# A change to a kernel

A Trainium2 kernel in raw Bass. Each change is traced through the code before it is run; then its result is given, and at the end why.

## The inputs

From the reference program:

~~~python
kernel_name = 'mk_seq_preln_d1_jaxref_r8_93c2b7'
_drawn_inputs = setup_inputs
def setup_inputs(seed: int=0):
    np.random.seed(seed)
    _w = jnp.asarray
    def _L0_attn_setup():
        import jax, jax.numpy as jnp
        import numpy as np
        B, T, D = (2, 256, 128)
        H, DH = (16, 64)
        BASE = 10000.0
        def _rotate_half(u):
            u1, u2 = (u[..., :u.shape[-1] // 2], u[..., u.shape[-1] // 2:])
            return jnp.concatenate((-u2, u1), axis=-1)
        def _rope_cos_sin(seq_len, dim, dtype):
            inv_freq = 1.0 / BASE ** (jnp.arange(0, dim, 2, dtype=jnp.float32) / dim)
            t = jnp.arange(seq_len, dtype=jnp.float32)
            freqs = jnp.einsum('i,j->ij', t, inv_freq)
            emb = jnp.concatenate((freqs, freqs), axis=-1)
            return (emb.astype(dtype), jnp.cos(emb).astype(dtype), jnp.sin(emb).astype(dtype))
        key = jax.random.key(seed)
        k1, k2, k3 = jax.random.split(key, 3)
        x = jax.random.normal(k1, (B, T, D), dtype=jnp.float32)
        qkv_w = jax.random.normal(k2, (3 * H * DH, D), dtype=jnp.float32) * np.sqrt(2.0 / (3 * H * DH))
        out_w = jax.random.normal(k3, (D, H * DH), dtype=jnp.float32) * np.sqrt(2.0 / D)
        return {'x': x, 'qkv_w': qkv_w, 'out_w': out_w}
    _L0_attn_in = _L0_attn_setup()
    def _L0_ffn_setup():
        import jax, jax.numpy as jnp
        import numpy as np
        CAPACITY_FACTOR = 1.25
        key = jax.random.key(seed)
        ks = jax.random.split(key, 6)
        B, S, H, E = (4, 512, 128, 8)
        scale = 1.0 / np.sqrt(H)
        return {'tokens': jax.random.normal(ks[0], (B, S, H), dtype=jnp.float32), 'gate_w': jax.random.normal(ks[1], (E, H), dtype=jnp.float32) * scale, 'w1': jax.random.normal(ks[2], (E, H, H), dtype=jnp.float32) * scale, 'b1': jax.random.normal(ks[3], (E, H), dtype=jnp.float32) * 0.01, 'w2': jax.random.normal(ks[4], (E, H, H), dtype=jnp.float32) * scale, 'b2': jax.random.normal(ks[5], (E, H), dtype=jnp.float32) * 0.01}
    _L0_ffn_in = _L0_ffn_setup()
    _d = {'L0_attn_x': _L0_attn_in['x'], 'L0_attn_qkv_w': _L0_attn_in['qkv_w'], 'L0_attn_out_w': _L0_attn_in['out_w'], 'L0_ffn_gate_w': _L0_ffn_in['gate_w'], 'L0_ffn_w1': _L0_ffn_in['w1'], 'L0_ffn_b1': _L0_ffn_in['b1'], 'L0_ffn_w2': _L0_ffn_in['w2'], 'L0_ffn_b2': _L0_ffn_in['b2']}
    _x0 = _d['L0_attn_x']
    _d['L0_attn_x'] = jax.random.normal(jax.random.fold_in(jax.random.key(seed), 1), (2, 1024, 128), dtype=_x0.dtype)
    del _x0
    return _d
def setup_inputs(seed=0):
    import zlib
    import numpy as np
    out = dict(_drawn_inputs(seed))
    spreads = {}
    factors = {}
    for name, (base, spread) in spreads.items():
        noise = np.random.default_rng([zlib.crc32(name.encode()), seed]).standard_normal(out[name].shape)
        drawn = base * np.exp(spread * noise) if base else spread * noise
        out[name] = jnp.asarray(drawn.astype(out[name].dtype))
    for name, factor in factors.items():
        out[name] = (out[name] * factor).astype(out[name].dtype)
    return out
~~~

## The kernel

This version passes the check below. Parts that the changes do not touch are left out, as marked.

~~~python
from contextlib import ExitStack
import concourse.bass as bass
from concourse import mybir
F32 = mybir.dt.float32
F32R = mybir.dt.float32r
BF16 = mybir.dt.bfloat16
I32 = mybir.dt.int32
ALU = mybir.AluOpType
ACT = mybir.ActivationFunctionType
AX = mybir.AxisListType
P = 128
MASKED = -3.0e38
EPS = 1e-5
UNITS = [(0, 0), (0, 1), (1, 0), (1, 1)]
KT = [4, 8, 4, 8]
# ... lines 16 to 20 left out
X_STEP = 4
J_STEP = 8
def step_order():
# ... lines 24 to 31 left out
    order = []
    for n, (u, ki) in enumerate(events):
        order.append(("T", u, ki))
        order.append(("PV", 1 if n < LAG else 0, *events[n - LAG]))
        ahead = 1 if u == 3 else 0
        if UNITS[u][1] == 1:
            if ki < 4:
                order.append(("S", ahead, (u + 1) % 4, ki))
            if ki == 7:
                order.append(("S", ahead, (u + 2) % 4, 0))
        elif ki < 3:
# ... lines 43 to 48 stand in the diff
    for item in order:
        if item[0] == "S" and item[3] < 3:
            held.append(item)
            continue
        out.append(item)
        if item[0] == "T":
            out += held
            held = []
# ... lines 57 to 62 stand in the diff
def bank_before(item, first, last):
    n, back = SHARED.index(item), 0
    while True:
        n -= 1
        if n < 0:
            if first:
# ... lines 69 to 74 left out
def attention_moe_kernel(nc, x, qkv_wT, out_wT, gate_wT, w1T, b1T, w2T, b2, cos, sin, ident_in, mask_in, lower_in, out):
    N, D = x.shape
    TILES = N // P
    B = 2
    QT = TILES // B
    E = gate_wT.shape[1]
    CAP = int(1.25 * N / E)
    PAIRS = qkv_wT.shape[1] // 384
    HEADS = 2 * PAIRS
    STEPS = 2 * PAIRS
    x_v = x.rearrange("(t p) d -> p t d", p=P)
    out_v = out.rearrange("(t p) d -> p t d", p=P)
    with ExitStack() as ctx:
        def sb(name, shape, dt=F32):
            return ctx.enter_context(nc.sbuf_tensor(name, shape, dt))
        def ps(name, shape, dt=F32):
            return ctx.enter_context(nc.psum_tensor(name, shape, dt))
        def sem(name):
            return ctx.enter_context(nc.semaphore(name))
        y = sb("y", [P, TILES, D])
        w_qkv = sb("w_qkv", [P, PAIRS * 384])
        w_out = sb("w_out", [P, HEADS, D])
        w_gate = sb("w_gate", [P, E])
        cos_s = sb("cos_s", [P, QT, 64])
        sin_s = sb("sin_s", [P, QT, 64])
        ident = sb("ident", [P, P])
        mask_f = sb("mask_f", [P, P])
        mask = sb("mask", [P, P], BF16)
        ident_b = sb("ident_b", [P, P], BF16)
        lower = sb("lower", [P, E, E])
        ones = sb("ones", [P, P])
# ... lines 106 to 112 stand in the diff
        xnT = sb("xnT", [P, N])
        qkv = sb("qkv", [P, QT, 384])
        roped = sb("roped", [P, QT, 256])
        rope_sin = sb("rope_sin", [P, 4, 256])
        qk_pair = sb("qk_pair", [P, 2, 2, 2, 512], F32R)
        q_st = sb("q_st", [P, 2, 2, 1024], F32R)
        k_st = sb("k_st", [P, 2, 2, 2, 1024], F32R)
        v_st = sb("v_st", [P, 2, QT, 2, P], F32R)
        p0 = sb("p0", [P, 1280])
        p1 = sb("p1", [P, 3328])
        pt_hi0 = sb("pt_hi0", [P, 1408], F32R)
        pt_lo0 = sb("pt_lo0", [P, 1408], F32R)
        pt_hi1 = sb("pt_hi1", [P, 3456], F32R)
        pt_lo1 = sb("pt_lo1", [P, 3456], F32R)
        neg_max = sb("neg_max", [P, S_STEP])
# ... lines 128 to 145 stand in the diff
        proj_done = sem("proj_done")
        qkv_ready = sem("qkv_ready")
        rope_part = sem("rope_part")
        rope_ready = sem("rope_ready")
        turned = sem("turned")
        qk_hi_ready = sem("qk_hi_ready")
        qk_ready = sem("qk_ready")
        spread = [sem(f"spread_half{hf}") for hf in range(2)]
# ... lines 154 to 165 left out
        y_added = sem("y_added")
        gate_done = sem("gate_done")
        gate_step = sem("gate_step")
        gate_exp = sem("gate_exp")
        gate_shift = sem("gate_shift")
        count_part = sem("count_part")
        count_done = sem("count_done")
# ... lines 173 to 177 left out
        f_e = sem("f_e")
        f_act = sem("f_act")
        f_step = sem("f_step")
        f_y = sem("f_y")
# ... lines 182 to 203 stand in the diff
        w2_s = qkv[:, 0, 128:256]
        hs = o_t[:, 0, :]
        flag = sb("flag", [P, 1], I32)
        def p_off(c, j):
            return sum((4 * c + i + 1) * P for i in range(j))
        def pt_cols(c, ki):
            start = 0
            for k in range(ki + 1):
                first = max(0, k - 4 * c)
# ... lines 213 to 223 left out
        def s_cols(u, j):
            wide = UNITS[u][1] == 1
            return s_ps[:, j % 2, :] if wide else s_ps[:, j % 2, 512 * (j // 2):512 * (j // 2) + 512]
        def at(per_step, p, b, i):
            return p * (2 * per_step) + (b * per_step + i)
        def run(eng, step):
            for b in range(B):
                step(0, b, b == 0, False)
            with eng.Fori(1, PAIRS - 1) as p:
                for b in range(B):
                    step(p, b, False, False)
            for b in range(B):
                step(PAIRS - 1, b, False, b == 1)
        def skipped(item, first, last):
# ... lines 238 to 256 stand in the diff
                    for k in range(2):
                        sp.wait_ge(qk_ready, at(X_STEP, p, b, 2 * hf + k + 1))
                        for h in range(2):
                            rows = slice(64 * h, 64 * h + 64)
                            for half in (slice(0, 64), slice(64, 128)):
                                if k:
                                    sp.dma_start(k_st[half, b, h, :, cols].bitcast(F32),
                                                 qk_pair[rows, hf, 1, :, :].bitcast(F32)).then_inc(spread[hf], 16)
# ... lines 265 to 277 left out
            with sp.If(kept):
                def load_expert(e):
# ... lines 280 to 282 left out
                    sp.dma_start(b2r, b2[bass.ds(e, 1)]).then_inc(fw_load, 16)
                load_expert(0)
                with sp.Fori(1, E) as e:
                    sp.wait_ge(f_add, e * 4)
                    load_expert(e)
                sp.wait_ge(f_add, 4 * E)
                sp.dma_start(out_v, y[:, :, :]).then_inc(stored, 16)
                sp.wait_ge(stored, 32)
# ... lines 291 to 313 stand in the diff
                                       ALU.mult).then_inc(rope_part, 1)
                    pool.wait_ge(rope_part, at(6, p, b, 3 * hf + 3))
                    pool.tensor_tensor(dst, dst, by_sin, ALU.add).then_inc(rope_ready, 1)
            def values(p, b, reused):
                v = qkv[:, :, 256:384].rearrange("p t (h d) -> p t h d", d=64)
                if reused:
                    pool.wait_ge(pv_done, at(4, p, b - 2, 4))
                dst = v_st[:, b, :, :, :]
                pool.tensor_tensor(dst[:, :, :, 0:64], v, ones[:, 0:1].unsqueeze(2).unsqueeze(3).to_broadcast(
# ... lines 323 to 346 stand in the diff
                    act.wait_ge(v_ready, at(1, p, b, 0))
                act.wait_ge(proj_done, at(J_STEP, p, b, t + 1))
                nc.scalar.activation(qkv[:, t, :], bank(("J", t))[:, 0:384], ACT.Copy).then_inc(qkv_ready, 1)
            def high(p, b, xi, first):
                hf, k = xi // 2, xi % 2
                if not first:
                    act.wait_ge(spread[hf], 16 * at(SPREADS, p, b, 0))
                act.wait_ge(turned, at(X_STEP, p, b, xi + 1))
                nc.scalar.activation(qk_pair[:, hf, k, 0, :], bank(("X", xi)), ACT.Copy,
                                     scale=1.0 if k else 0.125).then_inc(qk_hi_ready, 1)
            def exps(p, b, u, j, early):
                c = UNITS[u][1]
                w = (4 * c + j + 1) * P
                if j == 0 and not early:
                    act.wait_ge(pt_ready, at(T_STEP, p, b, [-8, 0, 4, 12][u]))
                act.wait_ge(max_ready, at(S_STEP, p, b, 4 * u + j + 1))
                o = p_off(c, j)
                nc.scalar.activation(probs[c][:, o:o + w], s_cols(u, j)[:, 0:w], ACT.Exp,
# ... lines 365 to 373 stand in the diff
                        _, u, ki = item
                        c = UNITS[u][1]
                        if ki == 0 and not (first and u < 2):
                            act.wait_ge(pv_done, at(4, p, b, u - 1))
                        act.wait_ge(pt_ready, at(T_STEP, p, b, T_OF[u] + ki + 1))
                        o, w, _, pad = pt_cols(c, ki)
                        nc.scalar.activation(pt_hi[c][:, o + pad:o + w], bank(item)[:, 0:w - pad],
                                             ACT.Copy).then_inc(pt_hi_ready, 1)
                    elif item[0] == "PV":
                        _, d, u, ki = item
                        if ki == KT[u] - 1:
                            if not (first and d == 0 and u < 2):
                                act.wait_ge(y_done, at(4, p, b - d, u - 1))
                            act.wait_ge(pv_done, at(4, p, b - d, u + 1))
                            nc.scalar.activation(o_t[:, u % 2, :], o_ps[:, :], ACT.Copy).then_inc(o_ready, 1)
                    elif item[0] == "S":
                        _, d, u, j = item
                        exps(p, b + d, u, j, first and d == 0 and u < 2)
                    elif item[0] == "J":
# ... lines 393 to 414 stand in the diff
                with act.Fori(0, E) as e:
                    act.wait_ge(fw_load, e * 64 + 64)
                    for g in range(4):
                        act.wait_ge(f_h, e * 4 + (g + 1))
                        nc.scalar.activation(z_s, o_ps[:, :], ACT.Identity, bias=b1c).then_inc(f_z, 1)
                        act.wait_ge(f_z, e * 4 + (g + 1))
                        nc.scalar.activation(e_s, z_s, ACT.Exp, scale=-1.0).then_inc(f_e, 1)
# ... lines 422 to 446 stand in the diff
                link[0] += 1
                dve.wait_ge(gate_step, link[0])
            def low(p, b, xi):
                hf, k = xi // 2, xi % 2
                dve.wait_ge(qk_hi_ready, at(X_STEP, p, b, xi + 1))
                nc.vector.scalar_tensor_tensor(out=qk_pair[:, hf, k, 1, :], in0=bank(("X", xi)),
                                               scalar=1.0 if k else 0.125, in1=qk_pair[:, hf, k, 0, :],
                                               op0=ALU.mult, op1=ALU.subtract).then_inc(qk_ready, 1)
# ... lines 455 to 459 left out
            def add_y(p, b, u, item):
                c = UNITS[u][1]
                dve.wait_ge(probs_ready, at(S_STEP, p, b, 4 * u + 4))
                nc.vector.reciprocal(inv_sum[:, u, :], row_sum[:, u, :]).then_inc(inv_ready, 1)
                dve.wait_ge(inv_ready, at(4, p, b, u + 1))
                dve.wait_ge(y_done, at(4, p, b, u + 1))
                for j in range(4):
                    rows = y[:, QT * (b % 2) + 4 * c + j, :]
                    ins = nc.vector.scalar_tensor_tensor(out=rows, in0=bank(item)[:, j * P:(j + 1) * P],
                                                         scalar=inv_sum[:, u, j:j + 1], in1=rows,
# ... lines 470 to 476 stand in the diff
                        _, u, ki = item
                        c = UNITS[u][1]
                        o, w, _, pad = pt_cols(c, ki)
                        dve.wait_ge(pt_hi_ready, at(T_STEP, p, b, T_OF[u] + ki + 1))
                        nc.vector.tensor_tensor(pt_lo[c][:, o + pad:o + w], bank(item)[:, 0:w - pad],
                                                pt_hi[c][:, o + pad:o + w], ALU.subtract).then_inc(pt_split, 1)
                    elif item[0] == "S":
                        maxes(p, b + item[1], item[2], item[3])
                    elif item[0] == "Y":
                        if not (first and item[1] == 0 and item[2] == 0):
                            dve.wait_ge(y_added, at(4, p, b - item[1], item[2]))
# ... lines 488 to 504 stand in the diff
            run(dve, step)
# ... lines 506 to 540 stand in the diff
                        dve.wait_ge(f_e, e * 4 + (g + 1))
                        nc.vector.tensor_scalar(e_s, e_s, 1.0, None, ALU.add).then_inc(f_step, 1)
                        dve.wait_ge(f_step, e * 8 + (2 * g + 1))
                        nc.vector.reciprocal(e_s, e_s).then_inc(f_step, 1)
                        dve.wait_ge(f_step, e * 8 + (2 * g + 2))
                        nc.vector.tensor_tensor(hs, z_s, e_s, ALU.mult).then_inc(f_act, 1)
                        dve.wait_ge(f_we, e + 1)
                        dve.wait_ge(f_y, e * 4 + (g + 1))
                        for j in range(4):
                            rows = y[:, 4 * g + j, :]
                            ins = nc.vector.scalar_tensor_tensor(out=rows, in0=m_ps[:, j * P:(j + 1) * P],
                                                                 scalar=we[:, 4 * g + j:4 * g + j + 1], in1=rows,
                                                                 op0=ALU.mult, op1=ALU.add)
                        ins.then_inc(f_add, 1)
                        dve.wait_ge(f_add, e * 4 + (g + 1))
# ... lines 556 to 569 stand in the diff
                elif item[0] == "J":
                    pe.wait_ge(qkv_ready, at(J_STEP, p, b, item[1] + 1))
                elif item[0] == "X":
                    pe.wait_ge(qk_ready, at(X_STEP, p, b, item[1] + 1))
                else:
                    pe.wait_ge(y_added, at(4, p, b, item[2] + 1))
# ... lines 576 to 582 stand in the diff
                taken(p, b - back + own, was)
            def project(p, b, t):
                w = w_qkv[:, bass.ds(p * 384, 384)] if b < 2 else w_qkv[:, bass.ds(p * 384 + 384, 384)]
                col = (QT * (b % 2) + t) * P
                nc.tensor.matmul(bank(("J", t))[:, 0:384], xnT[:, col:col + P], w, start=True, stop=True).then_inc(proj_done, 1)
            def turn(p, b, xi):
                hf, k = xi // 2, xi % 2
                pe.wait_ge(rope_ready, at(2, p, b, hf + 1))
                for t in range(4):
                    src = roped[:, 4 * hf + t, k * P:(k + 1) * P]
                    mm = nc.tensor.transpose(bank(("X", xi))[:, t * P:(t + 1) * P], src, ident[:, :])
                mm.then_inc(turned, 1)
            def scores(p, b, u, j, early):
# ... lines 596 to 604 left out
                for lo in range(0, width, 512):
# ... lines 606 to 609 left out
                    mm = nc.tensor.matmul(o, q, k_st[:, b % 2, h, 1, lo:hi], start=False, stop=not diag)
                mm = nc.tensor.matmul(s_cols(u, j)[:, qt * P:(qt + 1) * P], ident_b[:, :], mask[:, :],
                                      start=False, stop=True)
                mm.then_inc(scores_ready, 1)
            def values(p, b, u, ki):
                h, c = UNITS[u]
                pe.wait_ge(pt_split, at(T_STEP, p, b, T_OF[u] + ki + 1))
                o, w, first_col, _ = pt_cols(c, ki)
                v = v_st[:, b % 2, ki, h, :]
                last = ki == KT[u] - 1
                nc.tensor.matmul(o_ps[:, first_col:512], v, pt_hi[c][:, o:o + w], start=(ki == 0), stop=False)
                mm = nc.tensor.matmul(o_ps[:, first_col:512], v, pt_lo[c][:, o:o + w], start=False, stop=last)
                if last:
                    mm.then_inc(pv_done, 1)
            def output(p, b, u, item):
                h = UNITS[u][0]
                pe.wait_ge(o_ready, at(4, p, b, u + 1))
                head = p * 2 + h if b >= 0 else p * 2 + (h - 2)
                w = w_out[:, bass.ds(head, 1), :].rearrange("p a d -> p (a d)")
                for j in range(4):
                    mm = nc.tensor.matmul(bank(item)[:, j * P:(j + 1) * P], o_t[:, u % 2, j * P:(j + 1) * P], w,
# ... lines 631 to 637 stand in the diff
                        bank_free(p, b, item, first, last)
                    if item[0] == "T":
                        _, u, ki = item
                        c = UNITS[u][1]
                        if ki == 0:
                            pe.wait_ge(probs_ready, at(S_STEP, p, b, 4 * u + 4))
                        j0 = max(0, ki - 4 * c)
                        for j in range(j0, 4):
                            o = p_off(c, j) + ki * P
                            mm = nc.tensor.transpose(bank(item)[:, (j - j0) * P:(j - j0 + 1) * P],
                                                     probs[c][:, o:o + P], ident[:, :])
                        mm.then_inc(pt_ready, 1)
                    elif item[0] == "PV":
                        _, d, u, ki = item
                        if ki == 0:
                            if not (first and u == 0):
                                pe.wait_ge(o_ready, at(4, p, b, u))
                            if u == 0:
                                pe.wait_ge(v_ready, at(1, p, b, 1))
                        values(p, b - d, u, ki)
                    elif item[0] == "S":
                        scores(p, b + item[1], item[2], item[3], False)
                    elif item[0] == "J":
                        project(p, b + 1, item[1])
                    elif item[0] == "X":
# ... lines 663 to 674 stand in the diff
                        taken(0, 0, ("J", was))
                project(0, 0, t)
            taken(0, 0, ("J", QT - 1))
            for xi in range(X_STEP):
                for was in range(xi):
# ... lines 680 to 685 stand in the diff
            run(pe, step)
            for ki in range(8 - LAG, 8):
                values(PAIRS - 1, 1, 3, ki)
# ... lines 689 to 703 stand in the diff
                with pe.Fori(0, E) as e:
                    pe.wait_ge(fw_load, e * 64 + 64)
                    for g in range(4):
                        nc.tensor.matmul(o_ps[:, :], w1_s, xnT[:, 512 * g:512 * g + 512],
                                         start=True, stop=True).then_inc(f_h, 1)
                        pe.wait_ge(f_act, e * 4 + (g + 1))
                        for j in range(4):
                            o = m_ps[:, j * P:(j + 1) * P]
                            nc.tensor.matmul(o, hs[:, j * P:(j + 1) * P], w2_s, start=True, stop=False)
                            mm = nc.tensor.matmul(o, ones[0:1, :], b2r, start=False, stop=True)
# ... lines 714 to 716 left out
def kernel(L0_attn_x, L0_attn_qkv_w, L0_attn_out_w, L0_ffn_gate_w, L0_ffn_w1, L0_ffn_b1, L0_ffn_w2, L0_ffn_b2):
# ... lines 718 to 721 left out
    nb, T, D = L0_attn_x.shape
    N = nb * T
    E = L0_ffn_gate_w.shape[0]
    HD = L0_attn_out_w.shape[1]
    DH = 64
# ... lines 727 to 731 left out
    cos = np.concatenate([cosv, cosv], 1).reshape(T // 128, 128, DH).transpose(1, 0, 2)
    sin = np.concatenate([-sinv, sinv], 1).reshape(T // 128, 128, DH).transpose(1, 0, 2)
# ... lines 734 to 755 left out
~~~

## The check

Each version is built for the chip and then run in the instruction-level simulator with its race detector on. The run must end, and the outputs must be finite and agree with the reference within bounds. A version can fail by a data race, a semaphore race, a deadlock, NaN or inf, wrong values, a read of memory that it has not written, or a refusal by the build. The simulator fills memory that was never written with NaN and refuses most reads of bytes that still belong to an earlier tile.

## Change 1, to the kernel above

~~~diff
--- before.py
+++ after.py
@@ -43,6 +43,19 @@
             order.append(("S", 0, u + 1, ki + 1))
         order += extra.get((u, ki), [])
     return order
+GATE = {
+    (3, 0): [("GN", 0)], (3, 2): [("GT", 0), ("GN", 1)], (3, 3): [("GL", 0)], (3, 4): [("GT", 1), ("GS", 0)],
+    (3, 5): [("GL", 1)], (3, 6): [("GS", 1)], (3, 7): [("GN", 2)],
+}
+def with_gate(order):
+    out = []
+    for item in order:
+        if item[0] == "T" and out:
+            out += GATE.get(at_event, [])
+        if item[0] == "T":
+            at_event = item[1:]
+        out.append(item)
+    return out + GATE[at_event]
 def exp_later(order):
     out = []
     held = [("S", 0, 1, 0)]
@@ -57,6 +70,8 @@
     return out
 ORDER = step_order()
 ACT_ORDER = exp_later(ORDER)
+LAST_ORDER = with_gate(ORDER)
+LAST_ACT_ORDER = with_gate(ACT_ORDER)
 RING = 3
 SHARED = [i for i in ORDER if i[0] in ("T", "J", "X", "Y")]
 BANK = {item: n % RING for n, item in enumerate(SHARED)}
@@ -106,7 +121,6 @@
         stats = sb("stats", [P, TILES, 6])
         mean_var = sb("mean_var", [P, TILES, 2])
         ve = sb("ve", [P, TILES])
-        sd = sb("sd", [P, TILES])
         r0 = sb("r0", [P, TILES])
         r1 = sb("r1", [P, TILES])
         rstd = sb("rstd", [P, TILES])
@@ -128,18 +142,26 @@
         row_sum = sb("row_sum", [P, 4, 4])
         inv_sum = sb("inv_sum", [P, 4, 4])
         o_t = sb("o_t", [P, 2, 512])
-        xn = roped[:, :, :].rearrange("p t (a d) -> p (t a) d", a=2)
+        minus_half = sb("minus_half", [P, 1])
+        xn_at = [p1[:, 0:2048].rearrange("p (t d) -> p t d", d=D),
+                 roped[:, :, :].rearrange("p t (a d) -> p (t a) d", a=2)]
         s_ps = ps("s_ps", [P, 2, 1024])
         o_ps = ps("o_ps", [P, 512])
         ring_ps = ps("ring_ps", [P, RING, 512])
         m_ps = ring_ps[:, 0, :]
-        load_x = sem("load_x")
+        logits_ps = s_ps[:, 1, 0:TILES * E].rearrange("p (t e) -> p t e", e=E)
+        counts_ps = s_ps[:, 1, 512:512 + E]
+        load_x = [sem(f"load_x{g}") for g in range(4)]
+        load_i = sem("load_i")
+        load_t = sem("load_t")
         load_c = sem("load_c")
+        load_w0 = sem("load_w0")
         load_w = sem("load_w")
         load_o = sem("load_o")
         const_ready = sem("const_ready")
+        const_pool = sem("const_pool")
         ln_step = sem("ln_step")
-        sd_ready = sem("sd_ready")
+        root_ready = sem("root_ready")
         xn_ready = sem("xn_ready")
         xn_turned = sem("xn_turned")
         xnT_ready = sem("xnT_ready")
@@ -182,22 +204,22 @@
         f_we = sem("f_we")
         f_add = sem("f_add")
         f_end = sem("f_end")
-        lg = p0[:, 0:128].rearrange("p (t e) -> p t e", e=E)
-        ex = p0[:, 128:256].rearrange("p (t e) -> p t e", e=E)
-        pr = p0[:, 256:384].rearrange("p (t e) -> p t e", e=E)
-        sel = p0[:, 384:512].rearrange("p (t e) -> p t e", e=E)
-        wt = p0[:, 512:640].rearrange("p (t e) -> p t e", e=E)
-        g_max = p0[:, 640:656]
-        g_sum = p0[:, 656:672]
-        g_inv = p0[:, 672:688]
+        spare = qkv[:, 1:QT, :].rearrange("p t c -> p (t c)")
+        def by_tile(n):
+            return spare[:, n * TILES * E:(n + 1) * TILES * E].rearrange("p (t e) -> p t e", e=E)
+        shifted, ex, pr, sel = [by_tile(n) for n in range(4)]
+        g_max = sb("g_max", [P, TILES])
+        g_sum = sb("g_sum", [P, TILES])
+        g_inv = sb("g_inv", [P, TILES])
+        gt, eq = [spare[:, 4 * TILES * E + n * 4 * E * E:4 * TILES * E + (n + 1) * 4 * E * E].rearrange(
+            "p (t e f) -> p t e f", e=E, f=E) for n in range(2)]
         cnt = p0[:, 688:696]
         keep = p0[:, 696:704]
         any_kept = p0[:, 704:705]
         we = p0[:, 720:736]
+        wt = p0[:, 512:640].rearrange("p (t e) -> p t e", e=E)
         b1c = p0[:, 740:741]
         b2r = p0[0:1, 768:896]
-        gt = p1[:, 0:1024].rearrange("p (t e j) -> p t e j", e=E, j=E)
-        eq = p1[:, 1024:2048].rearrange("p (t e j) -> p t e j", e=E, j=E)
         z_s = p1[:, 2048:2560]
         e_s = p1[:, 2560:3072]
         w1_s = qkv[:, 0, 0:128]
@@ -238,19 +260,24 @@
             back = item[0] in ("PV", "Y") and item[1] == 1
             ahead = item[0] in ("J", "X") or (item[0] == "S" and item[1] == 1)
             return (first and back) or (last and ahead)
+        def rope_operands(hf):
+            t0 = 4 * hf
+            def by_head(a):
+                return a.rearrange("p t (s d) -> p t s d", d=64)
+            def table(tab, lo, n):
+                return tab[:, t0:t0 + 4, lo:lo + n].unsqueeze(2).to_broadcast([P, 4, 4, n])
+            return by_head(qkv[:, t0:t0 + 4, 0:256]), by_head(roped[:, t0:t0 + 4, :]), by_head(rope_sin[:, :, :]), table
         @block.sync
         def _(sp):
-            sp.dma_start(y[:, 0:QT, :], x_v[:, 0:QT, :]).then_inc(load_x, 16)
-            sp.dma_start(y[:, QT:TILES, :], x_v[:, QT:TILES, :]).then_inc(load_x, 16)
-            sp.dma_start(ident[:, :], ident_in).then_inc(load_c, 16)
-            sp.dma_start(w_qkv[:, :], qkv_wT).then_inc(load_w, 16)
-            sp.dma_start(cos_s[:, :, :], cos).then_inc(load_c, 16)
-            sp.dma_start(sin_s[:, :, :], sin).then_inc(load_c, 16)
-            sp.dma_start(mask_f[:, :], mask_in).then_inc(load_c, 16)
-            sp.dma_start(lower[:, :, :], lower_in).then_inc(load_c, 16)
+            def load_rows(g):
+                sp.dma_start(y[:, 4 * g:4 * g + 4, :], x_v[:, 4 * g:4 * g + 4, :]).then_inc(load_x[g], 16)
+            load_rows(0)
+            load_rows(1)
+            sp.dma_start(w_qkv[:, 0:384], qkv_wT[:, 0:384]).then_inc(load_w0, 16)
+            load_rows(2)
+            load_rows(3)
             sp.dma_start(w_out[0:64, :, :], out_wT).then_inc(load_o, 16)
             sp.dma_start(w_out[64:128, :, :], out_wT).then_inc(load_o, 16)
-            sp.dma_start(w_gate[:, :], gate_wT).then_inc(load_o, 16)
             def spread_step(p, b):
                 for hf in range(2):
                     cols = slice(512 * hf, 512 * hf + 512)
@@ -291,23 +318,18 @@
             sp.nop()
         @block.gpsimd
         def _(pool):
-            def rope(p, b, first):
+            def root(n):
+                pool.wait_ge(ln_step, n + 1)
+                cols = slice(4 * (n % 4), 4 * (n % 4) + 4)
+                pool.tensor_tensor(r0[:, cols], ve[:, cols], minus_half[:, 0:1].to_broadcast([P, 4]),
+                                   ALU.pow).then_inc(root_ready, 1)
+            def rope(p, b):
                 for hf in range(2):
-                    t0 = 4 * hf
-                    src = qkv[:, t0:t0 + 4, 0:256].rearrange("p t (s d) -> p t s d", d=64)
-                    dst = roped[:, t0:t0 + 4, :].rearrange("p t (s d) -> p t s d", d=64)
-                    by_sin = rope_sin[:, :, :].rearrange("p t (s d) -> p t s d", d=64)
-                    def table(tab, lo, n):
-                        return tab[:, t0:t0 + 4, lo:lo + n].unsqueeze(2).to_broadcast([P, 4, 4, n])
                     pool.wait_ge(qkv_ready, at(J_STEP, p, b, 4 * hf + 4))
-                    if first:
-                        pool.wait_ge(load_c, 16 * 5)
-                        pool.wait_ge(xn_turned, 4)
-                    else:
-                        pool.wait_ge(turned, at(X_STEP, p, b - 1, 2 * hf + 2))
+                    pool.wait_ge(turned, at(X_STEP, p, b - 1, 2 * hf + 2))
+                    src, dst, by_sin, table = rope_operands(hf)
                     pool.tensor_tensor(dst, src, table(cos_s, 0, 64), ALU.mult).then_inc(rope_part, 1)
-                    if hf or not first:
-                        pool.wait_ge(rope_ready, at(2, p, b, hf))
+                    pool.wait_ge(rope_ready, at(2, p, b, hf))
                     pool.tensor_tensor(by_sin[:, :, :, 0:32], src[:, :, :, 32:64], table(sin_s, 0, 32),
                                        ALU.mult).then_inc(rope_part, 1)
                     pool.tensor_tensor(by_sin[:, :, :, 32:64], src[:, :, :, 0:32], table(sin_s, 32, 32),
@@ -323,24 +345,37 @@
                     [P, QT, 2, 64]), ALU.mult).then_inc(v_hi_ready, 1)
                 pool.wait_ge(v_hi_ready, at(1, p, b, 1))
                 pool.tensor_tensor(dst[:, :, :, 64:128], v, dst[:, :, :, 0:64], ALU.subtract).then_inc(v_ready, 1)
+            pool.memset(minus_half[:, :], -0.5).then_inc(const_pool, 1)
+            pool.wait_ge(const_pool, 1)
+            for n in range(4):
+                root(n)
             pool.wait_ge(const_ready, 7)
-            for b in range(B):
-                rope(0, b, b == 0)
-                values(0, b, False)
+            pool.wait_ge(qkv_ready, J_STEP)
+            values(0, 0, False)
+            rope(0, 1)
+            values(0, 1, False)
             with pool.Fori(1, PAIRS) as p:
                 for b in range(B):
-                    rope(p, b, False)
+                    rope(p, b)
                     values(p, b, True)
+            for n in range(4, 8):
+                root(n)
         @block.scalar
         def _(act):
-            def deviation(n):
-                act.wait_ge(ln_step, n)
-                nc.scalar.activation(sd[:, :], ve[:, :], ACT.Sqrt).then_inc(sd_ready, 1)
-            def xn_copy(n0):
-                for g in range(4):
-                    act.wait_ge(xn_turned, n0 + g + 1)
-                    nc.scalar.activation(xnT[:, 512 * g:512 * g + 512], ring_ps[:, g % 2, :],
-                                         ACT.Copy).then_inc(xnT_ready, 1)
+            act.dma_start(ident[:, :], ident_in).then_inc(load_i, 16)
+            act.dma_start(cos_s[:, :, :], cos).then_inc(load_t, 16)
+            act.dma_start(sin_s[:, :, :], sin).then_inc(load_t, 16)
+            act.dma_start(mask_f[:, :], mask_in).then_inc(load_c, 16)
+            act.dma_start(w_qkv[:, 384:PAIRS * 384], qkv_wT[:, 384:PAIRS * 384]).then_inc(load_w, 16)
+            act.dma_start(lower[:, :, :], lower_in).then_inc(load_c, 16)
+            act.dma_start(w_gate[:, :], gate_wT).then_inc(load_o, 16)
+            def xn_copy(g, bank_of_g, again):
+                act.wait_ge(xn_turned, 4 * again + g + 1)
+                nc.scalar.activation(xnT[:, 512 * g:512 * g + 512], bank_of_g, ACT.Copy).then_inc(xnT_ready, 1)
+            def gate_exps(g):
+                act.wait_ge(gate_shift, g + 1)
+                nc.scalar.activation(ex[:, 4 * g:4 * g + 4, :], shifted[:, 4 * g:4 * g + 4, :],
+                                     ACT.Exp).then_inc(gate_exp, 1)
             def project(p, b, t, first):
                 if t == 0 and not first:
                     act.wait_ge(rope_ready, at(2, p, b, 0))
@@ -365,9 +400,7 @@
                                      bias=neg_max[:, 4 * u + j:4 * u + j + 1],
                                      accum_out=row_sum[:, u, j:j + 1]).then_inc(probs_ready, 1)
             def step(p, b, first, last):
-                start = first or (isinstance(p, int) and p == 0)
-                pend = []
-                for item in ACT_ORDER:
+                for item in LAST_ACT_ORDER if last else ACT_ORDER:
                     if skipped(item, first, last):
                         continue
                     if item[0] == "T":
@@ -393,22 +426,27 @@
                         project(p, b + 1, item[1], False)
                     elif item[0] == "X":
                         high(p, b + 1, item[1], False)
-            deviation(1)
-            xn_copy(0)
+                    elif item[0] == "GT":
+                        xn_copy(item[1], s_ps[:, 0, 0:512], True)
+                    elif item[0] == "GS":
+                        gate_exps(item[1])
+            for g in range(2):
+                xn_copy(g, ring_ps[:, g, :], False)
             for t in range(QT):
                 project(0, 0, t, True)
             for xi in range(X_STEP):
                 high(0, 0, xi, True)
+            for g in range(2, 4):
+                xn_copy(g, ring_ps[:, g - 2, :], False)
             for j in range(4):
                 exps(0, 0, 0, j, True)
             run(act, step)
             act.wait_ge(y_done, 4 * STEPS - 2)
             act.wait_ge(pv_done, 4 * STEPS)
             nc.scalar.activation(o_t[:, 1, :], o_ps[:, :], ACT.Copy).then_inc(o_ready, 1)
-            deviation(2)
-            xn_copy(4)
-            act.wait_ge(gate_shift, 1)
-            nc.scalar.activation(ex, lg, ACT.Exp).then_inc(gate_exp, 1)
+            for g in range(2, 4):
+                xn_copy(g, s_ps[:, 0, 0:512], True)
+                gate_exps(g)
             act.wait_ge(flag_ready, 1)
             kept = act.value_load(flag[0:1, 0:1], min_val=0, max_val=1)
             with act.If(kept):
@@ -422,25 +460,54 @@
             act.nop()
         @block.vector
         def _(dve):
-            def layernorm(k):
-                for t in range(TILES):
-                    nc.vector.bn_stats(stats[:, t, :], y[:, t, :]).then_inc(gate_step, 1)
-                dve.wait_ge(gate_step, link[0] + TILES)
-                for t in range(TILES):
-                    nc.vector.bn_aggr(mean_var[:, t, :], stats[:, t, :]).then_inc(gate_step, 1)
-                dve.wait_ge(gate_step, link[0] + 2 * TILES)
-                link[0] += 2 * TILES
-                nc.vector.tensor_scalar(ve[:, :], mean_var[:, :, 1], EPS, None, ALU.add).then_inc(ln_step, 1)
-                dve.wait_ge(sd_ready, k)
-                after(nc.vector.reciprocal(r0[:, :], sd[:, :]))
-                after(nc.vector.tensor_tensor(r1[:, :], r0[:, :], r0[:, :], ALU.mult))
-                after(nc.vector.tensor_tensor(r1[:, :], r1[:, :], ve[:, :], ALU.mult))
-                after(nc.vector.tensor_scalar(r1[:, :], r1[:, :], -0.5, 1.5, ALU.mult, ALU.add))
-                after(nc.vector.tensor_tensor(rstd[:, :], r0[:, :], r1[:, :], ALU.mult))
-                for t in range(TILES):
-                    ins = nc.vector.tensor_scalar(xn[:, t, :], y[:, t, :], mean_var[:, t, 0:1], rstd[:, t:t + 1],
-                                                  ALU.subtract, ALU.mult)
-                    ins.then_inc(xn_ready, 1)
+            def layernorm(g, again):
+                tiles = range(4 * g, 4 * g + 4)
+                cols = slice(4 * g, 4 * g + 4)
+                for t in tiles:
+                    ins = nc.vector.bn_stats(stats[:, t, :], y[:, t, :])
+                    if t < tiles[-1]:
+                        ins.then_inc(gate_step, 1)
+                        link[0] += 1
+                after(ins)
+                for t in tiles:
+                    ins = nc.vector.bn_aggr(mean_var[:, t, :], stats[:, t, :])
+                    if t < tiles[-1]:
+                        ins.then_inc(gate_step, 1)
+                        link[0] += 1
+                after(ins)
+                nc.vector.tensor_scalar(ve[:, cols], mean_var[:, cols, 1], EPS, None, ALU.add).then_inc(ln_step, 1)
+                dve.wait_ge(root_ready, 4 * again + g + 1)
+                after(nc.vector.tensor_tensor(r1[:, cols], r0[:, cols], r0[:, cols], ALU.mult))
+                after(nc.vector.tensor_tensor(r1[:, cols], r1[:, cols], ve[:, cols], ALU.mult))
+                after(nc.vector.tensor_scalar(r1[:, cols], r1[:, cols], -0.5, 1.5, ALU.mult, ALU.add))
+                after(nc.vector.tensor_tensor(rstd[:, cols], r0[:, cols], r1[:, cols], ALU.mult))
+                for t in tiles:
+                    ins = nc.vector.tensor_scalar(xn_at[again][:, t, :], y[:, t, :], mean_var[:, t, 0:1],
+                                                  rstd[:, t:t + 1], ALU.subtract, ALU.mult)
+                ins.then_inc(xn_ready, 1)
+            def choose(g):
+                cols = slice(4 * g, 4 * g + 4)
+                wide, square = [P, 4, E], [P, 4, E, E]
+                logits = logits_ps[:, cols, :]
+                dve.wait_ge(gate_done, g + 1)
+                after(nc.vector.tensor_reduce(g_max[:, cols], logits, AX.X, ALU.max))
+                nc.vector.tensor_tensor(shifted[:, cols, :], logits, g_max[:, cols].unsqueeze(2).to_broadcast(wide),
+                                        ALU.subtract).then_inc(gate_shift, 1)
+                dve.wait_ge(gate_exp, g + 1)
+                after(nc.vector.tensor_reduce(g_sum[:, cols], ex[:, cols, :], AX.X, ALU.add))
+                after(nc.vector.reciprocal(g_inv[:, cols], g_sum[:, cols]))
+                after(nc.vector.tensor_tensor(pr[:, cols, :], ex[:, cols, :],
+                                              g_inv[:, cols].unsqueeze(2).to_broadcast(wide), ALU.mult))
+                other = pr[:, cols, :].unsqueeze(2).to_broadcast(square)
+                own = pr[:, cols, :].unsqueeze(3).to_broadcast(square)
+                nc.vector.tensor_tensor(gt[:, :, :, :], other, own, ALU.is_gt).then_inc(gate_step, 1)
+                link[0] += 1
+                after(nc.vector.tensor_tensor(eq[:, :, :, :], other, own, ALU.is_equal))
+                after(nc.vector.tensor_tensor(eq[:, :, :, :], eq[:, :, :, :],
+                                              lower[:, :, :].unsqueeze(1).to_broadcast(square), ALU.mult))
+                after(nc.vector.tensor_tensor(gt[:, :, :, :], gt[:, :, :, :], eq[:, :, :, :], ALU.add))
+                after(nc.vector.tensor_reduce(sel[:, cols, :], gt[:, :, :, :], AX.X, ALU.add))
+                after(nc.vector.tensor_scalar(sel[:, cols, :], sel[:, cols, :], 2.0, None, ALU.is_lt))
             link = [0]
             def after(ins):
                 ins.then_inc(gate_step, 1)
@@ -470,7 +537,7 @@
                                                          op0=ALU.mult, op1=ALU.add)
                 ins.then_inc(y_added, 1)
             def step(p, b, first, last):
-                for item in ORDER:
+                for item in LAST_ORDER if last else ORDER:
                     if skipped(item, first, last):
                         continue
                     if item[0] == "T":
@@ -488,17 +555,42 @@
                         add_y(p, b - item[1], item[2], item)
                     elif item[0] == "X":
                         low(p, b + 1, item[1])
+                    elif item[0] == "GN":
+                        dve.wait_ge(y_added, 4 * STEPS - (1 if item[1] == 2 else 4))
+                        layernorm(item[1], True)
+                    elif item[0] == "GS":
+                        choose(item[1])
+            def rope_first():
+                for hf in range(2):
+                    dve.wait_ge(qkv_ready, 4 * hf + 4)
+                    src, dst, by_sin, table = rope_operands(hf)
+                    nc.vector.tensor_tensor(dst, src, table(cos_s, 0, 64), ALU.mult).then_inc(rope_part, 1)
+                    if hf:
+                        dve.wait_ge(rope_ready, 1)
+                    nc.vector.tensor_tensor(by_sin[:, :, :, 0:32], src[:, :, :, 32:64], table(sin_s, 0, 32),
+                                            ALU.mult).then_inc(rope_part, 1)
+                    nc.vector.tensor_tensor(by_sin[:, :, :, 32:64], src[:, :, :, 0:32], table(sin_s, 32, 32),
+                                            ALU.mult).then_inc(rope_part, 1)
+                    dve.wait_ge(rope_part, 3 * hf + 3)
+                    nc.vector.tensor_tensor(dst, dst, by_sin, ALU.add).then_inc(rope_ready, 1)
+                    for k in range(2):
+                        low(0, 0, 2 * hf + k)
             nc.vector.memset(ones[:, :], 1.0).then_inc(const_ready, 1)
             for t in (pt_hi0, pt_lo0, pt_hi1, pt_lo1):
                 n = t.shape[1]
                 nc.vector.memset(t[:, n - 256:n - 128].bitcast(F32), 0.0).then_inc(const_ready, 1)
-            dve.wait_ge(load_c, 16 * 5)
+            for g in range(2):
+                dve.wait_ge(load_x[g], 16)
+                layernorm(g, False)
+            dve.wait_ge(load_i, 16)
+            nc.vector.tensor_copy(ident_b[:, :], ident[:, :]).then_inc(const_ready, 1)
+            dve.wait_ge(load_c, 32)
             nc.vector.tensor_copy(mask[:, :], mask_f[:, :]).then_inc(const_ready, 1)
-            nc.vector.tensor_copy(ident_b[:, :], ident[:, :]).then_inc(const_ready, 1)
-            dve.wait_ge(load_x, 32)
-            layernorm(1)
-            for xi in range(X_STEP):
-                low(0, 0, xi)
+            dve.wait_ge(load_t, 32)
+            rope_first()
+            for g in range(2, 4):
+                dve.wait_ge(load_x[g], 16)
+                layernorm(g, False)
             for j in range(4):
                 maxes(0, 0, 0, j)
             maxes(0, 0, 1, 0)
@@ -506,35 +598,20 @@
             dve.wait_ge(y_added, 4 * STEPS - 1)
             add_y(PAIRS - 1, 1, 3, ("Y", 1, 3))
             dve.wait_ge(y_added, 4 * STEPS)
-            layernorm(2)
-            dve.wait_ge(gate_done, 1)
-            logits = m_ps[:, 0:TILES * E].rearrange("p (t e) -> p t e", e=E)
-            wide = [P, TILES, E]
-            after(nc.vector.tensor_reduce(g_max, logits, AX.X, ALU.max))
-            nc.vector.tensor_tensor(lg, logits, g_max.unsqueeze(2).to_broadcast(wide), ALU.subtract).then_inc(gate_shift, 1)
-            dve.wait_ge(gate_exp, 1)
-            after(nc.vector.tensor_reduce(g_sum, ex, AX.X, ALU.add))
-            after(nc.vector.reciprocal(g_inv, g_sum))
-            after(nc.vector.tensor_tensor(pr, ex, g_inv.unsqueeze(2).to_broadcast(wide), ALU.mult))
-            other = pr.unsqueeze(2).to_broadcast([P, TILES, E, E])
-            own = pr.unsqueeze(3).to_broadcast([P, TILES, E, E])
-            nc.vector.tensor_tensor(gt, other, own, ALU.is_gt).then_inc(gate_step, 1)
-            link[0] += 1
-            after(nc.vector.tensor_tensor(eq, other, own, ALU.is_equal))
-            after(nc.vector.tensor_tensor(eq, eq, lower[:, :, :].unsqueeze(1).to_broadcast([P, TILES, E, E]), ALU.mult))
-            after(nc.vector.tensor_tensor(gt, gt, eq, ALU.add))
-            after(nc.vector.tensor_reduce(sel, gt, AX.X, ALU.add))
-            after(nc.vector.tensor_scalar(sel, sel, 2.0, None, ALU.is_lt))
-            nc.vector.tensor_reduce(cnt, sel.rearrange("p t e -> p e t"), AX.X, ALU.add).then_inc(count_part, 1)
+            layernorm(3, True)
+            choose(2)
+            choose(3)
+            nc.vector.tensor_reduce(cnt, sel[:, :, :].rearrange("p t e -> p e t"), AX.X, ALU.add).then_inc(count_part, 1)
             dve.wait_ge(count_done, 1)
-            after(nc.vector.tensor_scalar(keep, m_ps[:, 256:256 + E], float(CAP), None, ALU.is_le))
+            after(nc.vector.tensor_scalar(keep, counts_ps, float(CAP), None, ALU.is_le))
             after(nc.vector.tensor_reduce(any_kept, keep, AX.X, ALU.max))
             nc.vector.tensor_copy(flag[:, :], any_kept).then_inc(flag_ready, 1)
             dve.wait_ge(flag_ready, 1)
             kept = dve.value_load(flag[0:1, 0:1], min_val=0, max_val=1)
             with dve.If(kept):
-                after(nc.vector.tensor_tensor(sel, sel, keep.unsqueeze(1).to_broadcast(wide), ALU.mult))
-                after(nc.vector.tensor_tensor(wt, pr, sel, ALU.mult))
+                after(nc.vector.tensor_tensor(sel[:, :, :], sel[:, :, :], keep.unsqueeze(1).to_broadcast([P, TILES, E]),
+                                              ALU.mult))
+                after(nc.vector.tensor_tensor(wt, pr[:, :, :], sel[:, :, :], ALU.mult))
                 with dve.Fori(0, E) as e:
                     nc.vector.tensor_copy(we.unsqueeze(2), wt[:, :, bass.ds(e, 1)]).then_inc(f_we, 1)
                     for g in range(4):
@@ -556,14 +633,21 @@
             dve.nop()
         @block.tensor
         def _(pe):
-            def turn_xn(n0):
-                for g in range(4):
-                    pe.wait_ge(xn_ready, n0 + 4 * g + 4)
-                    if g >= 2:
-                        pe.wait_ge(xnT_ready, n0 // 4 + g - 1)
-                    for t in range(4):
-                        mm = nc.tensor.transpose(ring_ps[:, g % 2, t * P:(t + 1) * P], xn[:, 4 * g + t, :], ident[:, :])
-                    mm.then_inc(xn_turned, 1)
+            def turn_xn(g, bank_of_g, again):
+                pe.wait_ge(xn_ready, 4 * again + g + 1)
+                for t in range(4):
+                    mm = nc.tensor.transpose(bank_of_g[:, t * P:(t + 1) * P], xn_at[again][:, 4 * g + t, :], ident[:, :])
+                mm.then_inc(xn_turned, 1)
+            def turn_again(g):
+                if g:
+                    pe.wait_ge(xnT_ready, 4 + g)
+                turn_xn(g, s_ps[:, 0, 0:512], True)
+            def gate_logits(g):
+                pe.wait_ge(xnT_ready, 4 + g + 1)
+                for t in range(4 * g, 4 * g + 4):
+                    mm = nc.tensor.matmul(logits_ps[:, t, :], xnT[:, t * P:(t + 1) * P], w_gate[:, :],
+                                          start=True, stop=True)
+                mm.then_inc(gate_done, 1)
             def taken(p, b, item):
                 if item[0] == "T":
                     pe.wait_ge(pt_split, at(T_STEP, p, b, T_OF[item[1]] + item[2] + 1))
@@ -576,7 +660,7 @@
             def bank_free(p, b, item, first, last):
                 before = bank_before(item, first, last)
                 if before is None:
-                    pe.wait_ge(qk_ready, X_STEP)
+                    pe.wait_ge(xnT_ready, 4)
                     return
                 was, back = before
                 own = {"T": 0, "J": 1, "X": 1, "Y": -was[1] if was[0] == "Y" else 0}[was[0]]
@@ -631,7 +715,7 @@
                                           start=True, stop=True)
                 mm.then_inc(y_done, 1)
             def step(p, b, first, last):
-                for item in ORDER:
+                for item in LAST_ORDER if last else ORDER:
                     if skipped(item, first, last):
                         continue
                     if item[0] in ("T", "J", "X", "Y"):
@@ -663,12 +747,15 @@
                         turn(p, b + 1, item[1])
                     elif item[0] == "Y":
                         output(p, b - item[1], item[2], item)
-            pe.wait_ge(load_c, 16 * 5)
-            turn_xn(0)
-            pe.wait_ge(xnT_ready, 4)
-            pe.wait_ge(load_w, 16)
-            pe.wait_ge(load_o, 48)
-            pe.wait_ge(const_ready, 7)
+                    elif item[0] == "GT":
+                        turn_again(item[1])
+                    elif item[0] == "GL":
+                        gate_logits(item[1])
+            pe.wait_ge(load_i, 16)
+            for g in range(2):
+                turn_xn(g, ring_ps[:, g, :], False)
+            pe.wait_ge(xnT_ready, 2)
+            pe.wait_ge(load_w0, 16)
             for t in range(QT):
                 for was in range(t):
                     if BANK["J", was] == BANK["J", t]:
@@ -680,6 +767,12 @@
                     if BANK["X", was] == BANK["X", xi]:
                         taken(0, 0, ("X", was))
                 turn(0, 0, xi)
+            taken(0, 0, ("X", X_STEP - 1))
+            for g in range(2, 4):
+                turn_xn(g, ring_ps[:, g - 2, :], False)
+            pe.wait_ge(load_w, 16)
+            pe.wait_ge(load_o, 48)
+            pe.wait_ge(const_ready, 7)
             for j in range(4):
                 scores(0, 0, 0, j, True)
             scores(0, 0, 1, 0, False)
@@ -689,15 +782,12 @@
             pe.wait_ge(y_added, 4 * STEPS - 1)
             pe.wait_ge(pt_split, T_STEP * STEPS)
             output(PAIRS - 1, 1, 3, ("Y", 1, 3))
-            pe.wait_ge(y_added, 4 * STEPS)
-            turn_xn(TILES)
-            pe.wait_ge(xnT_ready, 8)
-            for t in range(TILES):
-                mm = nc.tensor.matmul(m_ps[:, t * E:(t + 1) * E], xnT[:, t * P:(t + 1) * P], w_gate[:, :],
-                                      start=True, stop=True)
-            mm.then_inc(gate_done, 1)
+            turn_again(2)
+            gate_logits(2)
+            turn_again(3)
+            gate_logits(3)
             pe.wait_ge(count_part, 1)
-            nc.tensor.matmul(m_ps[:, 256:256 + E], ones[:, :], cnt, start=True, stop=True).then_inc(count_done, 1)
+            nc.tensor.matmul(counts_ps, ones[:, :], cnt, start=True, stop=True).then_inc(count_done, 1)
             pe.wait_ge(flag_ready, 1)
             kept = pe.value_load(flag[0:1, 0:1], min_val=0, max_val=1)
             with pe.If(kept):
~~~

### Trace

1. Hunks in order.
- `GATE`, `with_gate`, `LAST_ORDER`, `LAST_ACT_ORDER`: GN/GT/GL/GS items enter the last step.
- `sd` removed; `minus_half`; `xn_at` = `p1[:, 0:2048]` (first norm), `roped` (second); `logits_ps` = `s_ps[:, 1, 0:128]`, `counts_ps` = `s_ps[:, 1, 512:520]`; load semaphores split; `root_ready`, `const_pool`.
- Gate buffers move into `qkv[:, 1:QT, :]`.
- `rope_operands`; SP loads x in four groups.
- Pool: `root` with `ALU.pow`; first rope leaves Pool.
- ACT: seven DMAs, `xn_copy`, `gate_exps`.
- DVE: `layernorm(g, again)`, `choose`, `rope_first`, prologue, epilogue.
- PE: `turn_xn`, `turn_again`, `gate_logits`, `bank_free`, prologue, epilogue.

2. Load counts. TILES=16, QT=8, E=8, PAIRS=8, STEPS=16. `load_c` has two DMAs, waited at 32. `load_t` has two, waited at 32. `load_o` has two from SP and one from ACT, waited at 48. `load_i`, `load_w0`, `load_w` and each `load_x[g]` have one, waited at 16. Every wait is the full total, so no partial count can pass one.

3. Root handshake. DVE runs norms g=0,1,2,3, then GN 0,1,2 and 3. `ln_step` counts 1..8, `root(n)` waits n+1, DVE waits `root_ready` at `4*again+g+1`. The counts match. `root(4)` rewrites `r0[:, 0:4]`; DVE's last read of it was followed by an `after` wait ahead of the fifth `ln_step` increment. Pool reads SBUF only. Whether Pool accepts `ALU.pow` in `tensor_tensor`, the Trainium skill does not say. The base `ve` is at least EPS, so positive.

4. Prologue deadlock? Pool blocks in `root(2)` until DVE's `layernorm(2)`, which follows `rope_first`. `rope_first` needs `qkv_ready` 4 and 8. With `first` true, ACT's `project(0, 0, t, True)` waits only on `proj_done`. `low` needs `qk_hi_ready`, hence `turned`, hence DVE's own `rope_ready`. Nothing there needs Pool. `const_ready` reaches 1+4+2=7 before `rope_first`. No cycle.

5. Ring banks in the prologue. PE transposes g=0,1 into banks 0,1, then waits `xnT_ready` 2 before the J writes; `project(0,0,t)` reads `xnT` columns 0..1023, which those two copies wrote. `taken(0, 0, ("X", 3))` waits `qk_ready` 4, which follows all four `low` and `high` reads, before g=2,3 overwrite banks 0,1. `bank_free` now waits `xnT_ready` 4 when `before is None`. Which items return None is decided in lines 69 to 74, left out. The first transpose item carries that wait if it returns None, and later PE writes are issued after it.

6. `xn_at[0]` aliases `p1`. `probs` is defined in lines left out; its widths (512+...+1024 = 3328) match `p1` for c=1. PE reads `p1[:, 1024:2048]` in `turn_xn(2)`, `turn_xn(3)`. The first exp into `p1` is the held `("S", 0, 1, 0)` on ACT. ACT has waited `xn_turned` 4 in `xn_copy(3)` before `run`. Closed by that wait.

7. First rope on DVE. `dve.wait_ge(rope_ready, 1)` orders the reuse of `rope_sin`; `rope_part` 3 and 6 match `at(6, 0, 0, ...)`. Pool's `rope(0, 1)` waits `turned` at(4,0,0,2)=2 and `rope_ready` at(2,0,1,0)=2, then `rope_part` 9. Could DVE and Pool increments of `rope_part` mix? Pool's first comes after `qkv_ready` 12, and ACT's t=0 copy waited `rope_ready` at(2,0,1,0)=2, after all six DVE increments. Pool's `cos_s` read is ordered through the same chain behind `load_t`. `values(0,0)` has the new `qkv_ready` 8 wait.

8. GN waits. `y_added` 60 covers steps 0..14, which complete batch 0 (tiles 0..7) for GN 0 and 1. Increment 60 comes from `("Y", 1, 3)` in the last step; its place sits in `extra`, left out, and the y_done wait of unit 1's PV copy puts it before unit 3. GN 2 reads tiles 8..11 (b=1, c=0, units 0 and 2), finished at increment 63, the value waited. It needs `("Y", 0, 2)` to precede the end of event (3,7) in DVE order. The unchanged epilogue `dve.wait_ge(y_added, 4 * STEPS - 1)` directly after `run` shows increment 63 is issued inside `run`, and `GATE[(3,7)]` is appended last. `layernorm(3, True)` follows the wait for 64.

9. `roped` as second `xn`. Its last PE reads are the X turns of step (7,0); DVE's `low` in that step waited `qk_hi_ready`, behind `turned`. The spare `qkv` region was last read by Pool's rope and values (7,1). `choose` waits `gate_done`, issued by PE after `pe.wait_ge(v_ready, ...)` in the last step. Both are ordered.

10. `s_ps` reuse. `turn_again(0)` writes `s_ps[:, 0, 0:512]` after event (3,2). The last scores are unit 3, j=0..3; PE's T(3,0) waits `probs_ready` at 4u+4=16 of the step, covering every exp, and each exp waited on its max. Look-ahead S items are skipped when `last`. `turn_again(g)` waits `xnT_ready` 4+g, the previous copy out of that bank. GT overwrites `xnT`, last read by J items of step (7,0), whose `proj_done` ACT waited on.

11. The logits bank. `s_ps[:, 1, 0:512]` is one 2 KiB bank, and all four groups' logits lie in it (columns 32g..32g+31). In the loop: `choose(0)` reads it after `gate_done` 1, at the end of event (3,4). `gate_logits(1)` comes after event (3,5), whose PV waits `pt_split` for a T item that DVE issues after `choose(0)` if LAG ≤ 1; LAG is left out. Also ACT's `gate_exps(0)` waits `gate_shift` 1, but ACT's `xn_copy(1)` precedes it, so `xnT_ready` 6 gives no order. This pair rests on unseen lines.

12. Epilogue, all lines printed. DVE: `layernorm(3, True)` increments `xn_ready` to 8, then `choose(2)` waits `gate_done` 3 and reads `logits_ps[:, 8:12, :]` twice. PE: `gate_logits(2)`, `turn_again(3)`, then `gate_logits(3)` waits `xnT_ready` 8. ACT order: `xn_copy(2)`, `gate_exps(2)`, `xn_copy(3)`. `gate_exps(2)` waits `gate_shift` 3, the increment on DVE's second and last logits read. `xn_copy(3)` is issued after it and raises `xnT_ready` to 8. So `gate_logits(3)` follows both reads. Closed.

13. `gate_logits(2)` against `choose(1)`: it waits `xnT_ready` 7, from `xn_copy(2)`, issued after `gate_exps(1)` waited `gate_shift` 2. Closed. For step 11's pair, PE's PV after T(3,5) is (3, 5−LAG). With LAG ≥ 1 as the epilogue's `range(8 - LAG, 8)` implies, and LAG=1, it waits for DVE's T(3,4), which precedes `choose(0)` (GS 0 is inserted at the end of event 4). This corrects step 11: PV gives no order. `bank_free` for T(3,5) waits on the item three back, also earlier. `gate_logits(1)` therefore writes columns 32..63 with no wait behind `gate_shift` 1, while DVE reads columns 0..31 of the same bank and quadrants. The Trainium skill, PSUM — Partial Sum Buffer, states that two engines on one bank × quadrant collide even at disjoint columns.

14. Remainder. `counts_ps` is the next bank, ordered by `count_part` and `count_done`. `o_ps` in the expert loop and `m_ps` follow `flag_ready`. `y_done` reader and ring use in the tail are unchanged.

15. Weighing. Counts match and no cycle appears. The one unordered pair is `gate_logits(1)` against `choose(0)`'s reads in the logits bank, at disjoint columns. No printed wait orders it, though the `Y` placement is unseen and a `y_added` wait there could only cover DVE work before `choose(0)` unless placed after event (3,4). The forecast is a PSUM bank conflict.

Verdict before the run: it fails with a data race (chance of passing: 40 in 100).

### Result

The version failed with a data race.

~~~text
PsumBankConflict: PSUM bank conflict (core 0): PE WRITE(s_ps) and the earlier DVE READ(s_ps) both use PSUM bank 2, partitions 0-31, and nothing orders them: the earlier instruction is DVE instruction #1134 and engine PE is only synchronized with DVE instructions through #1127.
Prior Instruction I-2558 : DVE TensorReduce wait:S[gate_done]>=1 out=[dt.float32@g_max_set:[[16, 128], [1, 4]]] in=[dt.float32@s_ps_set+1024:[[2048, 128], [8, 4], [1, 8]]] op=AluOpType.max axis=AxisListType.X  update:S[gate_step]++1
Current Instruction I-5064 :  PE Matmult wait:S[xnT_ready]>=6 out=[dt.float32@s_ps_set+1056:[[2048, 128], [1, 8]]] in=[dt.float32@w_gate_set:[[8, 128], [1, 8]], dt.float32@xnT_set+512:[[2048, 128], [1, 128]]] start_tensor_calc=True stop_tensor_calc=True tile_size=(128, 128) tile_position=(0, 0) 
~~~

## Trying a fix

Step 13 found this fault: PE's write at `s_ps_set+1056`, behind `xnT_ready>=6`, is `gate_logits(1)`; DVE #1134 is `choose(0)`'s maximum at `+1024`, and PE knows DVE only through #1127. A repair can put each later `gate_logits` behind both logits reads, which `gate_shift` marks.

~~~diff
--- before.py
+++ after.py
@@ -644,4 +644,6 @@
                 turn_xn(g, s_ps[:, 0, 0:512], True)
             def gate_logits(g):
+                if g:
+                    pe.wait_ge(gate_shift, g)
                 pe.wait_ge(xnT_ready, 4 + g + 1)
                 for t in range(4 * g, 4 * g + 4):
~~~

`gate_shift` g is raised by the second logits read of `choose(g - 1)`, and the first read is complete by then, so both are covered. No cycle appears: that increment needs only `gate_done` g and work that PE issued earlier. Groups 2 and 3 were already ordered and gain only a direct wait. The remaining risk is a second fault in the tail or the expert branch that this conflict hid. Chance of passing: 86 in 100.

The patched version passed the check.

The simulator run confirms that the pair is now ordered with no cycle; the patched version was not run on a chip. The patch cures the fault and gives up the overlap of `gate_logits(1)` with DVE's reads. For groups 2 and 3 it adds a direct wait but no new order. The forecast's "needs only `gate_done` g and work that PE issued earlier" is false: `choose(2)` also stands behind `layernorm(3, True)`, which waits for Pool's `root(7)`.

## Why change 1 failed

The rule comes from the Trainium skill, PSUM — Partial Sum Buffer: two engines on one bank and quadrant collide even at disjoint columns. The earlier kernel incremented `gate_done` once, after all 16 logits matmuls, and DVE read only then.

By that page a chip would be harmed whenever the two accesses overlap: status 1004 and wrong elements in the colliding read, here of the gate logits (not run).

The trace in hindsight. Step 13 decided it. False steps:
- Step 6, "512+...+1024 = 3328": the widths are 640+768+896+1024 = 3328.
- Step 11, "if LAG ≤ 1": only LAG = 0 would order the pair; step 13 corrected this.
- Step 14, "ring use in the tail are unchanged": the tail's transposes, logits and counts moved from `ring_ps` to `s_ps`.

Step 13 guessed LAG = 1, and step 15 left the `Y` placement open; the message settles that no unseen wait orders the pair. Steps 5, 6 and 8 rested on left-out lines, and step 3 left `ALU.pow` on Pool open. The patched version keeps all of these, which settles them for the build and simulator, not for a chip.

To carry over. When one matmul-then-read phase is split into groups that share a PSUM bank and quadrant, even at disjoint columns, check for every group that the next PE write waits, directly or through a chain, on the previous group's last read. Where the chain runs through another engine, check that engine's issue order group by group.
